# A change to a kernel

A Trainium2 kernel in Tile for eight cores. Each change is traced through the code before it is run; then its result is given, and at the end why.

## The inputs

From the reference program:

~~~python
kernel_name = 'mk_prb_d1_jaxref_r8_a74348'
~~~

The reference program's inputs, by name, type and shape, before any split over the cores:

~~~text
L0_attn_x: bfloat16 [8, 512, 128]
L0_attn_Wqkv: bfloat16 [384, 128]
L0_attn_bqkv: bfloat16 [384]
L0_attn_Wo: bfloat16 [128, 128]
L0_attn_bo: bfloat16 [128]
L0_ffn_Wqkv: bfloat16 [6, 128, 3072]
L0_ffn_q_scale: bfloat16 [6, 64]
L0_ffn_k_scale: bfloat16 [6, 64]
L0_ffn_Wo: bfloat16 [6, 1024, 128]
L0_ffn_ln_g: bfloat16 [6, 128]
L0_ffn_ln_b: bfloat16 [6, 128]
L0_ffn_W1: bfloat16 [6, 128, 682]
L0_ffn_b1: bfloat16 [6, 682]
L0_ffn_W2: bfloat16 [6, 341, 128]
L0_ffn_b2: bfloat16 [6, 128]
~~~

## The kernel

This version passes the check below. Parts that the changes do not touch are left out, as marked.

~~~python
import math
import numpy as np
import concourse.bass as bass
import concourse.tile as tile
from concourse import mybir
BF = mybir.dt.bfloat16
F32 = mybir.dt.float32
A = mybir.AluOpType
AF = mybir.ActivationFunctionType
NPBF = mybir.dt.np(BF)
DEPTH, NH, DH, S, D, NI = 6, 16, 64, 512, 128, 341
MB = [(0, 128), (128, 128), (256, 85)]
HT = 256
def input_shard_spec():
    return {"L0_attn_x": (("core_a", "core_b", "hbm"), None, None)}
def _tables():
    half = np.arange(0, DH, 2, dtype=np.float64)
    inv_freq = 1.0 / 10000.0 ** (half / DH)
    t = np.arange(S, dtype=np.float64)
    fr = t[:, None] * inv_freq[None, :]
    base = (half + 0.4 * DH) / (1.4 * DH)
    sc = base[None, :] ** ((t[:, None] - S // 2) / 16.0)
    cos, sin = np.cos(fr).T, np.sin(fr).T
    sc = sc.T
    tab = np.stack([cos * sc, sin * sc, cos / sc, sin / sc], 0)
    tab = np.concatenate([tab, tab, tab, tab], 1)
    return tab.astype(NPBF)
def _masks():
    p = np.arange(128)[:, None]
    i = np.arange(64)[None, :]
    m0 = np.where((p >= i) & (p <= i + 32), 0.0, -1e30)
    m1 = np.where((p >= i + 32) & (p <= i + 64), 0.0, -1e30)
    mf = np.where(p >= 32, m0, -1e30)
# ... lines 34 to 39 stand in the diff
    PS = bass.MemoryType.PSUM
    tabD = nc.inline_tensor(_tables(), name="rot_tables")
    maskD = nc.inline_tensor(_masks(), name="band_masks")
    identD = nc.inline_tensor(np.eye(128).astype(NPBF), name="ident_bf")
    identFD = nc.inline_tensor(np.eye(128).astype(np.float32), name="ident_f32")
    cenD = nc.inline_tensor((np.eye(128) - 1.0 / 128).astype(NPBF), name="center")
    e4 = np.zeros((128, 32), np.float32)
    for p in range(128):
        e4[p, p // 32::4] = 1.0
    e4D = nc.inline_tensor(e4.astype(NPBF), name="onehot_pair")
    bc = np.zeros((128, 4, 128), np.float32)
    for hg in range(4):
        for p in range(128):
            bc[32 * hg + p // 32, hg, p] = 1.0
    bcD = nc.inline_tensor(bc.astype(NPBF), name="onehot_bcast")
    oh = np.zeros((128, 4, 32), np.float32)
    for hg in range(4):
        oh[:, hg, hg::4] = 1.0
    ohD = nc.inline_tensor(oh.astype(NPBF), name="onehot_head")
    import contextlib
    st = contextlib.ExitStack()
    with st:
        cst = st.enter_context(tc.tile_pool(name="cst", bufs=1))
# ... lines 63 to 71 stand in the diff
        def act(*a, **k):
            return nc.scalar.activation(*a, **k)
# ... lines 74 to 80 stand in the diff
        ident = cst.tile([128, 128], BF, name="ident")
        nc.sync.dma_start(ident[:], identD[:, :])
        identF = cst.tile([128, 128], F32, name="identF")
        nc.sync.dma_start(identF[:], identFD[:, :])
        wqkv, wo, w1, w2 = [], [], [], []
        Wq, Wod, W1d, W2d = ins["L0_ffn_Wqkv"], ins["L0_ffn_Wo"], ins["L0_ffn_W1"], ins["L0_ffn_W2"]
        def load_layer(l, q=nc.sync):
            t = wp.tile([128, 3072], BF, name="wqkv_", tag="wqkv")
            for half in range(2):
                q.dma_start(t[:, 1024 * half:1024 * half + 1024].rearrange("p (h j) -> p h j", j=32),
                                  Wq[l][:, 0:2048].rearrange("p (h x j) -> p x h j", x=2, j=32)[:, half])
            q.dma_start(t[:, 2048:3072], Wq[l][:, 2048:3072])
            wqkv.append(t)
            t = wp.tile([128, 8, 128], BF, name="wo_", tag="wo")
            q.dma_start(t[:], Wod[l].rearrange("(p r) d -> r p d", r=128))
            wo.append(t)
            t = wp.tile([128, 682], BF, name="w1_", tag="w1")
            q.dma_start(t[:], W1d[l])
            w1.append(t)
            t = wp.tile([128, 3, 128], BF, name="w2_", tag="w2")
            q.dma_start(t[:, 0:2, :], W2d[l][0:256].rearrange("(m r) d -> r m d", r=128))
            q.dma_start(t[0:85, 2, :], W2d[l][256:341])
            w2.append(t)
        load_layer(0)
        tabs = cst.tile([128, 4, S], BF, name="tabs")
        nc.sync.dma_start(tabs[:], tabD[:, :, :].rearrange("k p t -> p k t"))
        vp = cst.tile([6, 13, 128], BF, name="vp")
        nc.vector.memset(vp[:], 0.0)
        qs, ks = ins["L0_ffn_q_scale"], ins["L0_ffn_k_scale"]
        for i, src in ((0, qs), (2, ks)):
            for half in range(2):
                nc.scalar.dma_start(vp[:, i + half, :].rearrange("l (g j) -> l g j", j=32),
                                    src[:, 32 * half:32 * half + 32].unsqueeze(1).to_broadcast([6, 4, 32]))
# ... lines 114 to 117 left out
        for m, (o, n) in enumerate(MB):
            nc.scalar.dma_start(vp[:, 7 + m, 0:n], b1[:, o:o + n])
            nc.scalar.dma_start(vp[:, 10 + m, 0:n], b1[:, NI + o:NI + o + n])
        masks = cst.tile([128, 2, 512], BF, name="masks")
        nc.sync.dma_start(masks[:], maskD[:, :, :].rearrange("k p t -> p k t"))
        e4t = cst.tile([128, 32], BF, name="e4t")
        nc.sync.dma_start(e4t[:], e4D[:, :])
        bct = cst.tile([128, 4, 128], BF, name="bct")
        nc.sync.dma_start(bct[:], bcD[:, :, :])
        oht = cst.tile([128, 4, 32], BF, name="oht")
        nc.sync.dma_start(oht[:], ohD[:, :, :])
        cen = cst.tile([128, 128], BF, name="cen")
        nc.sync.dma_start(cen[:], cenD[:, :])
        o128 = cst.tile([128, 128], BF, name="o128")
        nc.vector.memset(o128[:], 1.0 / 128)
        eps = cst.tile([128, 1], F32, name="eps")
        nc.vector.memset(eps[:], 1e-5)
        nb32 = cst.tile([128, 1], F32, name="nb32")
        nc.vector.memset(nb32[:], -32.0 * math.log(2.0))
        nb64 = cst.tile([128, 1], F32, name="nb64")
        nc.vector.memset(nb64[:], -64.0 * math.log(2.0))
        wm = cst.tile([128, 3, 128], BF, name="wm")
        nc.scalar.dma_start(wm[:], ins["L0_attn_Wqkv"][:, :].rearrange("(k p) d -> p k d", p=128))
        wom = cst.tile([128, 16, 32], BF, name="wom")
        nc.gpsimd.memset(wom[:], 0.0)
        nc.scalar.dma_start(wom[:, :, 0:8], ins["L0_attn_Wo"][:, :].rearrange("o (r e) -> o r e", e=8))
        bqk = cst.tile([128, 2, 16], BF, name="bqk")
        nc.gpsimd.memset(bqk[:], 0.0)
        bm = ins["L0_attn_bqkv"][:].rearrange("(r c) -> c r", c=24)
        for g in range(4):
            for i in range(2):
                with nc.allow_non_contiguous_dma(reason="small bias"):
                    nc.scalar.dma_start(bqk[32 * g:32 * g + 8, i, :], bm[8 * i:8 * i + 8, :])
        bv = cst.tile([128, 4, 8], BF, name="bv")
        bvs = ins["L0_attn_bqkv"][:].rearrange("(b g c) -> g b c", g=4, c=24)
        for g in range(4):
            nc.scalar.dma_start(bv[32 * g:32 * g + 32, :, :], bvs[g:g + 1, :, 16:24].to_broadcast([32, 4, 8]))
        bo = cst.tile([128, 1], BF, name="bo")
        nc.scalar.dma_start(bo[:], ins["L0_attn_bo"][:].unsqueeze(1))
        X = [cst.tile([128, S], F32, name=f"X{i}") for i in range(2)]
        xs = [cst.tile([128, S], BF, name=f"xs{i}") for i in range(2)]
# ... lines 159 to 165 stand in the diff
        for c in range(4):
            nc.vector.bn_stats(stt[:, c, :], xf[:, c, :])
            nc.vector.bn_aggr(mv[:, c, :], stt[:, c, :])
# ... lines 169 to 175 stand in the diff
            nc.tensor.transpose(pt[:, 0:128], xn[:, c, :], identF[:])
            nc.vector.tensor_copy(X[0][:, 128 * c:128 * c + 128], pt[:, 0:128])
        def shift_copy(Xt, xst, lo, hi):
            nc.vector.tensor_copy(xst[0:64, lo:hi], Xt[0:64, lo:hi])
            a = max(lo, 1)
            nc.vector.tensor_copy(xst[64:128, a:hi], Xt[64:128, a - 1:hi - 1])
        shift_copy(X[0], xs[0], 0, 256)
        shift_copy(X[0], xs[0], 256, 512)
        nc.vector.tensor_copy(xnT[:], X[0][:])
        pv_ = gen.tile([128, 13, 8], BF, name="pv_", tag="gen")
        for i in range(13):
            nc.tensor.transpose(pv_[:, i, 0:6], vp[:, i, :], ident[0:6, 0:6])
        vec = cst.tile([128, 13, 6], F32, name="vec")
        nc.vector.tensor_copy(vec[:], pv_[:, :, 0:6])
        lnb = cst.tile([128, 6], BF, name="lnb")
# ... lines 191 to 198 stand in the diff
                    nc.vector.tensor_scalar(t[:, 4 * k + half, :], tabs[:, 2 * k, :], vec[:, 2 * k + half, l:l + 1], None, A.mult)
                    nc.vector.tensor_scalar(t[:, 4 * k + 2 + half, :], tabs[:, 2 * k + 1, :], vec[:, 2 * k + half, l:l + 1],
                                            -1.0 if half else 1.0, A.mult, A.mult)
            rt.append(t)
            t = wp.tile([128, 682], BF, name="w1g_", tag="w1g")
            nc.vector.tensor_scalar(t[:], w1[l][:], vec[:, 4, l:l + 1], None, A.mult)
            w1g.append(t)
            pb = gen.tile([128, 6], F32, name="pb", tag="gen")
            for m, (o, n) in enumerate(MB):
                nc.tensor.matmul(pb[0:n, m:m + 1], lhsT=w1[l][:, o:o + n], rhs=lnb[:, l:l + 1], start=True, stop=True)
                nc.tensor.matmul(pb[0:n, 3 + m:4 + m], lhsT=w1[l][:, NI + o:NI + o + n], rhs=lnb[:, l:l + 1], start=True, stop=True)
            t = wp.tile([128, 6], F32, name="b1p_", tag="b1p")
            for m, (o, n) in enumerate(MB):
                nc.vector.tensor_tensor(t[0:n, m:6:3], pb[0:n, m:6:3], vec[0:n, 7 + m:13:3, l], A.add)
            b1p.append(t)
        K = [kp.tile([128, 2, 4, 32 + S], BF, name="K", tag="K") for i in range(2)]
        for t in K:
            nc.gpsimd.memset(t[:, :, :, 0:32], 0.0)
# ... lines 217 to 277 stand in the diff
                    else:
                        nc.gpsimd.dma_start(vs[0:32, :], vnat_prev[(l, c - 1)][96:128, :])
# ... lines 280 to 328 stand in the diff
                            for q in range(2):
                                for hh in range(2):
                                    pair = 2 * hg + q
                                    nc.tensor.matmul(po[64 * hh:64 * hh + 64, hg, q, :],
# ... lines 333 to 474 stand in the diff
            pt = gen.tile([128, 128], F32, name="ptf", tag="gen")
            nc.tensor.transpose(pt[:], attnT[:, 128 * c:128 * c + 128], identF[:])
            nc.vector.tensor_tensor(mine[:, c, :], pt[:], x_tok[:, c, :], A.add)
        every = kp.tile([128, 8, 512], BF, name="every", tag="K")
        with tc.collective(replica_groups=[list(range(8))], shared_outs=[every[:]], sems=1) as cc:
            (recv,) = cc.sems
            cc.remote_dma_broadcast_einops(every[:], mine[:].rearrange("p c d -> p (c d)"), remote_sem=recv, repeat="R p f -> S p R f")
            cc.wait_inc(recv, 16, acquire=[every[:]])
        nc.sync.dma_start(out.rearrange("b (c p) d -> p b c d", p=128), every[:].rearrange("p b (c d) -> p b c d", c=4))
~~~

## The check

Each version is built for the chip and then run in the instruction-level simulator with its race detector on. The run must end, and the outputs must be finite and agree with the reference within bounds. A version can fail by a data race, a semaphore race, a deadlock, NaN or inf, wrong values, a read of memory that it has not written, or a refusal by the build. The simulator fills memory that was never written with NaN and refuses most reads of bytes that still belong to an earlier tile. Tile gives a tile its slot at its first write; tiles of one tag take their slots in the order in which the code first writes them, while other ready work may be reordered; a deadlock over slots is found when the kernel is built.

## Change 1, to the kernel above

~~~diff
--- before.py
+++ after.py
@@ -34,6 +34,36 @@
     full = np.broadcast_to(np.stack([m0, m1], 1)[:, None], (128, 4, 2, 64))
     first = np.broadcast_to(np.stack([mf, m1], 1)[:, None], (128, 4, 2, 64))
     return np.stack([full, first], 0).reshape(2, 128, 512).astype(NPBF)
+class Op:
+    def __init__(self, eng, cost, deps=(), alloc=None, free=(), lat=0.0):
+        self.eng, self.cost, self.deps, self.alloc, self.free, self.lat = eng, cost, deps, alloc, free, lat
+        self.end = 0.0
+class Merger:
+    SYNC = 0.15
+    def __init__(self, caps):
+        self.eng = {}
+        self.slots = {k: [0.0] * n for k, n in caps.items()}
+    def start(self, op):
+        t = self.eng.get(op.eng, 0.0)
+        for d in op.deps:
+            t = max(t, d.end + self.SYNC)
+        if op.alloc:
+            pool, n = op.alloc
+            fr = sorted(self.slots[pool])
+            if len(fr) < n:
+                return None
+            t = max(t, fr[n - 1] + self.SYNC)
+        return t
+    def emit(self, op):
+        t = self.start(op)
+        if op.alloc:
+            pool, n = op.alloc
+            self.slots[pool] = sorted(self.slots[pool])[n:]
+        self.eng[op.eng] = t + op.cost
+        op.end = t + op.cost + op.lat
+        for d in op.free:
+            pool, n = d.alloc
+            self.slots[pool] += [op.end] * n
 def kernel(tc, ins, outs):
     nc = tc.nc
     out = outs[0]
@@ -63,9 +93,9 @@
         wp = st.enter_context(tc.tile_pool(name="wp", bufs=2))
         kp = st.enter_context(tc.tile_pool(name="kp", bufs=2))
         sb = st.enter_context(tc.tile_pool(name="sb", bufs=2))
-        sm = st.enter_context(tc.tile_pool(name="sm", bufs=2))
-        gen = st.enter_context(tc.tile_pool(name="gen", bufs=3, space=PS))
-        pss = st.enter_context(tc.tile_pool(name="pss", bufs=3, space=PS))
+        sm = st.enter_context(tc.tile_pool(name="sm", bufs=1))
+        gen = st.enter_context(tc.tile_pool(name="gen", bufs=4, space=PS))
+        pss = st.enter_context(tc.tile_pool(name="pss", bufs=2, space=PS))
         psm = st.enter_context(tc.tile_pool(name="psm", bufs=1, space=PS))
         small = psm.tile([128, 2, HT], F32, name="small")
         pnd = st.enter_context(tc.tile_pool(name="pnd", bufs=1, space=PS))
@@ -74,7 +104,7 @@
         def after(later, earlier):
             tc.add_manual_dep(later.ins, earlier.ins.name,
                               mybir.DependencyInfo(mybir.DependencyClass.NoSync, mybir.DependencyReason.DATA), reason="order")
-        drp = st.enter_context(tc.tile_pool(name="drp", bufs=4, space=bass.MemoryType.DRAM))
+        drp = st.enter_context(tc.tile_pool(name="drp", bufs=2, space=bass.MemoryType.DRAM))
         nc.scalar.preload_act_table_set("natural_log_exp_and_others")
         x_tok = cst.tile([128, 4, 128], BF, name="x_tok")
         nc.sync.dma_start(x_tok[:], ins["L0_attn_x"][0].rearrange("(c p) d -> p c d", p=128))
@@ -159,7 +189,7 @@
         xnT = cst.tile([128, S], BF, name="xnT")
         for t in xs:
             nc.vector.memset(t[64:128, 0:1], 0.0)
-        xf = sb.tile([128, 4, 128], F32, name="xf", tag="rd")
+        xf = sb.tile([128, 4, 128], F32, name="xf", tag="xf", bufs=2)
         nc.vector.tensor_copy(xf[:], x_tok[:])
         stt = sm.tile([128, 4, 6], F32, name="stt")
         mv = cst.tile([128, 4, 2], F32, name="mv")
@@ -169,7 +199,7 @@
         rs = cst.tile([128, 4], F32, name="rs")
         nc.scalar.activation(rs[:], mv[:, :, 1], AF.Ln, bias=eps[:])
         nc.scalar.activation(rs[:], rs[:], AF.Exp, scale=-0.5)
-        xn = sb.tile([128, 4, 128], F32, name="xn", tag="rd")
+        xn = sb.tile([128, 4, 128], F32, name="xn", tag="xf", bufs=2)
         for c in range(4):
             nc.vector.tensor_scalar(xn[:, c, :], xf[:, c, :], mv[:, c, 0:1], rs[:, c:c + 1], A.subtract, A.mult)
             pt = gen.tile([128, 512], F32, name="pt", tag="gen")
@@ -191,8 +221,6 @@
         nc.vector.tensor_copy(lnb[:], vec[:, 5, :])
         rt, w1g, b1p = [], [], []
         def prep_layer(l):
-            if l > 0:
-                load_layer(l, nc.gpsimd)
             t = wp.tile([128, 8, S], BF, name="rt_", tag="rt")
             for k in range(2):
                 for half in range(2):
@@ -217,61 +245,125 @@
         vnat_prev = {}
         def half_stream(hf):
             lo = HT * hf
+            T = lambda n: f"{n}{hf}"
+            dx0 = []
             for l in range(DEPTH):
-                W = wqkv[l]
                 xsl = xs[0]
                 Kt = K[l % 2]
+                Ks = Kt[:, :, :, 32 + lo:32 + lo + HT]
+                small_ = small[:, hf, :]
                 def table(k):
                     return rt[l][:, k:k + 2, lo:lo + HT].unsqueeze(2).to_broadcast([128, 2, 4, HT])
-                raws, rbs = [None, None], [None, None]
-                Ks = Kt[:, :, :, 32 + lo:32 + lo + HT]
-                qa = sb.tile([128, 2, 4, HT], BF, name="qa", tag="qa", bufs=2)
-                for kind in (1, 0):
-                    raw = sb.tile([128, 2, 4, HT], BF, name="raw", tag="raw", bufs=3)
-                    n2 = small[:, hf, :]
+                raw, rb, m2t = {}, {}, {}
+                evs = {0: [], 1: []}
+                def project(kind, j):
+                    if j == 0:
+                        raw[kind] = sb.tile([128, 2, 4, HT], BF, name="raw", tag=T("raw"), bufs=2)
+                    for half in range(2):
+                        p = Op("PE", 0.43, dx0, alloc=("gen", 1))
+                        yield p
+                        ps = gen.tile([128, 2, HT], F32, name="psqk", tag="gen")
+                        for i in range(2):
+                            col = 1024 * half + 512 * kind + 128 * (2 * j + i)
+                            nc.tensor.matmul(ps[:, i, :], lhsT=wqkv[l][:, col:col + 128], rhs=xsl[:, lo:lo + HT], start=True, stop=True)
+                        e = Op("ACT", 0.48, [p], free=[p])
+                        yield e
+                        act(raw[kind][:, half, 2 * j:2 * j + 2, :], ps[:], AF.Copy)
+                        evs[kind].append(e)
+                def square(kind, j, out):
+                    q = Op("DVE", 0.6, evs[kind][2 * j:2 * j + 2])
+                    yield q
+                    sq = sb.tile([128, 2, 2, HT], BF, name="sq", tag=T("sq"), bufs=2)
+                    nc.vector.tensor_tensor(sq[:], raw[kind][:, :, 2 * j:2 * j + 2, :], raw[kind][:, :, 2 * j:2 * j + 2, :], A.mult)
+                    n = Op("PE", 0.43, [q])
+                    yield n
+                    for half in range(2):
+                        for i in range(2):
+                            hg = 2 * j + i
+                            nc.tensor.matmul(small_[32 * hg:32 * hg + 32], lhsT=e4t[:], rhs=sq[:, half, i, :],
+                                             start=(half == 0), stop=(half == 1), tile_position=(0, 32 * hg), skip_group_check=True)
+                    out.append(n)
+                def norm(kind, deps, out):
+                    o1 = Op("DVE", 0.33, deps)
+                    yield o1
+                    n2s = sm.tile([128, HT], F32, name="n2s", tag=T("n2s"))
+                    nc.vector.tensor_scalar(n2s[:], small_, 1e-24, None, A.max)
+                    o2 = Op("ACT", 0.31 + 0.05 + 0.31, [o1])
+                    yield o2
+                    act(n2s[:], n2s[:], AF.Ln)
+                    rc = sm.tile([128, HT], BF, name="rc", tag=T("rc"))
+                    act(rc[:], n2s[:], AF.Exp, scale=-0.5)
+                    out += [o2, rc]
+                def spread(kind, o2, rc, out):
+                    rb[kind] = sb.tile([128, 4, HT], BF, name="rb", tag=T("rb"), bufs=2)
+                    ps_ = []
                     for j in range(2):
-                        for half in range(2):
-                            ps = gen.tile([128, 2, HT], F32, name="psqk", tag="gen")
-                            for i in range(2):
-                                col = 1024 * half + 512 * kind + 128 * (2 * j + i)
-                                nc.tensor.matmul(ps[:, i, :], lhsT=W[:, col:col + 128], rhs=xsl[:, lo:lo + HT], start=True, stop=True)
-                            act(raw[:, half, 2 * j:2 * j + 2, :], ps[:], AF.Copy)
-                        sq = sb.tile([128, 2, 2, HT], BF, name="sq", tag="sq", bufs=2)
-                        nc.vector.tensor_tensor(sq[:], raw[:, :, 2 * j:2 * j + 2, :], raw[:, :, 2 * j:2 * j + 2, :], A.mult)
-                        for half in range(2):
-                            for i in range(2):
-                                hg = 2 * j + i
-                                nc.tensor.matmul(n2[32 * hg:32 * hg + 32], lhsT=e4t[:], rhs=sq[:, half, i, :],
-                                                 start=(half == 0), stop=(half == 1), tile_position=(0, 32 * hg), skip_group_check=True)
-                    n2s = sm.tile([128, HT], F32, name="n2s")
-                    nc.vector.tensor_scalar(n2s[:], n2, 1e-24, None, A.max)
-                    act(n2s[:], n2s[:], AF.Ln)
-                    rc = sm.tile([128, HT], BF, name="rc")
-                    act(rc[:], n2s[:], AF.Exp, scale=-0.5)
-                    rb = sb.tile([128, 4, HT], BF, name="rb", tag="rb", bufs=3)
-                    for j in range(2):
+                        p = Op("PE", 0.43, [o2], alloc=("gen", 1))
+                        yield p
                         pb_ = gen.tile([128, 2, HT], F32, name="pb_", tag="gen")
                         for i in range(2):
                             nc.tensor.matmul(pb_[:, i, :], lhsT=bct[:, 2 * j + i, :], rhs=rc[:], start=True, stop=True)
-                        act(rb[:, 2 * j:2 * j + 2, :], pb_[:], AF.Copy)
-                    o = Ks if kind else qa[:]
-                    m2 = sb.tile([128, 2, 4, HT], BF, name="m2", tag="m2", bufs=2)
-                    nc.vector.tensor_tensor(o, raw[:], table(4 * kind), A.mult)
-                    nc.vector.tensor_tensor(m2[:], raw[:], table(4 * kind + 2), A.mult)
+                        ps_.append((p, pb_))
+                    for j, (p, pb_) in enumerate(ps_):
+                        e = Op("ACT", 0.48, [p], free=[p])
+                        yield e
+                        act(rb[kind][:, 2 * j:2 * j + 2, :], pb_[:], AF.Copy)
+                        out.append(e)
+                qa = None
+                def rot_mul(kind, o):
+                    r = Op("DVE", 1.13, evs[kind])
+                    yield r
+                    nc.vector.tensor_tensor(o, raw[kind][:], table(4 * kind), A.mult)
+                    r = Op("DVE", 1.13)
+                    yield r
+                    m2t[kind] = sb.tile([128, 2, 4, HT], BF, name="m2", tag=T("m2"), bufs=1)
+                    nc.vector.tensor_tensor(m2t[kind][:], raw[kind][:], table(4 * kind + 2), A.mult)
+                def rot_add(kind, o):
+                    r = Op("DVE", 1.2)
+                    yield r
                     for half in range(2):
-                        nc.vector.tensor_tensor(o[:, half], o[:, half], m2[:, 1 - half], A.add)
-                    nc.vector.tensor_tensor(o, o, rb[:].unsqueeze(1).to_broadcast([128, 2, 4, HT]), A.mult)
-                    yield
-                vns, vss = [], []
+                        nc.vector.tensor_tensor(o[:, half], o[:, half], m2t[kind][:, 1 - half], A.add)
+                def rot_norm(kind, o, deps, out):
+                    r = Op("DVE", 1.13, deps)
+                    yield r
+                    nc.vector.tensor_tensor(o, o, rb[kind][:].unsqueeze(1).to_broadcast([128, 2, 4, HT]), A.mult)
+                    out.append(r)
+                n2k, nk, n2q, nq, rbk, rbq, Kd, Qd = [], [], [], [], [], [], [], []
+                yield from project(1, 0)
+                yield from project(1, 1)
+                yield from square(1, 0, n2k)
+                yield from square(1, 1, n2k)
+                yield from norm(1, n2k, nk)
+                yield from project(0, 0)
+                yield from rot_mul(1, Ks)
+                yield from spread(1, nk[0], nk[1], rbk)
+                yield from project(0, 1)
+                yield from square(0, 0, n2q)
+                yield from square(0, 1, n2q)
+                yield from norm(0, n2q, nq)
+                yield from rot_add(1, Ks)
+                yield from rot_norm(1, Ks, rbk, Kd)
+                yield from spread(0, nq[0], nq[1], rbq)
+                qa = sb.tile([128, 2, 4, HT], BF, name="qa", tag=T("qa"), bufs=1)
+                yield from rot_mul(0, qa[:])
+                vns, vss, vd = [], [], []
                 for cc in range(HT // 128):
                     c = lo // 128 + cc
-                    vn = sb.tile([128, 1024], BF, name="vn", tag="vn", bufs=4)
+                    vn = sb.tile([128, 1024], BF, name="vn", tag=T("vn"), bufs=3)
+                    es = []
                     for j in range(2):
+                        p = Op("PE", 0.43, dx0, alloc=("gen", 1))
+                        yield p
                         pv = gen.tile([128, 512], F32, name="psv", tag="gen")
                         nc.tensor.matmul(pv[:], lhsT=xsl[:, 128 * c:128 * c + 128],
-                                         rhs=W[:, 2048 + 512 * j:2560 + 512 * j], start=True, stop=True)
+                                         rhs=wqkv[l][:, 2048 + 512 * j:2560 + 512 * j], start=True, stop=True)
+                        e = Op("ACT", 0.48, [p], free=[p])
+                        yield e
                         act(vn[:, 512 * j:512 * j + 512], pv[:], AF.Copy)
-                    vs = sb.tile([128, 1024], BF, name="vs", tag="vs", bufs=3)
+                        es.append(e)
+                    d = Op("POOL", 2.0, es, lat=2.0)
+                    yield d
+                    vs = sb.tile([128, 1024], BF, name="vs", tag=T("vs"), bufs=2)
                     nc.gpsimd.dma_start(vs[32:128, :], vn[0:96, :])
                     if c == 0:
                         nc.gpsimd.memset(vs[0:32, :], 0.0)
@@ -280,49 +372,68 @@
                     vnat_prev[(l, c)] = vn
                     vns.append(vn)
                     vss.append(vs)
-                yield
-                att = sb.tile([128, 8, HT], BF, name="att", tag="att", bufs=2)
-                pT = sb.tile([128, 2, 4, 4, 2, 64], BF, name="pT", tag="pT", bufs=2)
-                dn = small[:, hf, :]
+                    vd.append(d)
+                yield from rot_add(0, qa[:])
+                yield from rot_norm(0, qa[:], rbq, Qd)
+                pT = sb.tile([128, 2, 4, 4, 2, 64], BF, name="pT", tag=T("m2"), bufs=1)
+                ex = []
                 for cc in range(2):
                     c = lo // 128 + cc
                     for gp in range(2):
+                        gs = (2 * gp, 2 * gp + 1)
+                        m = Op("PE", 0.86, alloc=("ss", 2))
+                        yield m
                         sss = {}
-                        for g in (2 * gp, 2 * gp + 1):
+                        for g in gs:
                             ss = pss.tile([128, 4, 2, 64], F32, name="ss", tag="ss")
                             nc.tensor.matmul(ss[:].rearrange("p a b t -> p (a b t)"), lhsT=ident[:],
                                              rhs=masks[:, 1 if c == 0 else 0, :], start=True, stop=False, skip_group_check=True)
                             sss[g] = ss
+                        q = Op("PE", 0.95, Qd + Kd)
+                        yield q
                         for hg in range(4):
                             for j in range(2):
                                 k0 = 128 * c + 32 * j
                                 q0 = 128 * cc + 64 * j
                                 for half in range(2):
-                                    for g in sss:
+                                    for g in gs:
                                         nc.tensor.matmul(sss[g][:, hg, j, :], lhsT=Kt[32 * g:32 * g + 32, half, hg, k0:k0 + 128],
                                                          rhs=qa[32 * g:32 * g + 32, half, hg, q0:q0 + 64],
                                                          start=False, stop=(half == 1), tile_position=(32 * g, 0), skip_group_check=True)
-                        for g in sss:
+                        e = Op("ACT", 0.96, [q], free=[m])
+                        yield e
+                        for g in gs:
                             act(pT[:, cc, g], sss[g][:], AF.Exp, scale=8.0)
-                    yield
+                        ex.append(e)
+                n = Op("PE", 0.86, ex)
+                yield n
                 for hg in range(4):
                     for g in range(4):
                         cg = 64 * (g % 2) + 32 * (g // 2)
-                        nc.tensor.matmul(dn[cg:cg + 32].rearrange("p (c t) -> p c t", c=2), lhsT=oht[:, hg, :], rhs=pT[:, :, g, hg].rearrange("p c j t -> p c (j t)"),
+                        nc.tensor.matmul(small_[cg:cg + 32].rearrange("p (c t) -> p c t", c=2), lhsT=oht[:, hg, :], rhs=pT[:, :, g, hg].rearrange("p c j t -> p c (j t)"),
                                          start=(hg == 0), stop=(hg == 3), tile_position=(0, cg), skip_group_check=True)
-                dl = sm.tile([128, HT], F32, name="dl")
-                act(dl[:], dn, AF.Ln, scale=2.0 ** -32)
-                dx = sm.tile([128, HT], BF, name="dx")
+                a_ = Op("ACT", 0.26 + 0.05 + 0.4, [n])
+                yield a_
+                dl = sm.tile([128, HT], F32, name="dl", tag=T("dl"))
+                act(dl[:], small_, AF.Ln, scale=2.0 ** -32)
+                dx = sm.tile([128, HT], BF, name="dx", tag=T("dx"))
                 act(dx[:], dl[:], AF.Exp, scale=-1.0, bias=nb32[:])
-                dd = drp.tile([128, HT], BF, name="dd")
+                w = Op("SP", 0.55, [a_], lat=2.0)
+                yield w
+                dd = drp.tile([128, HT], BF, name="dd", tag=T("dd"))
                 nc.sync.dma_start(dd[:, :], dx[:])
-                rd = sb.tile([128, 2, 4, HT], BF, name="rd", tag="rd", bufs=2)
+                r = Op("SP", 1.1, [w], lat=2.0)
+                yield r
+                rd = sb.tile([128, 2, 4, HT], BF, name="rd", tag=T("qa"), bufs=1)
                 for hh in range(2):
                     src = dd[64 * hh:64 * hh + 64, :].rearrange("(o q x) t -> o q (x t)", o=1, q=2)[:, :, 0:4 * HT]
                     nc.sync.dma_start(rd[64 * hh:64 * hh + 64].rearrange("p q a t -> p q (a t)"), src.to_broadcast([64, 2, 4 * HT]))
-                yield
+                att = sb.tile([128, 8, HT], BF, name="att", tag=T("raw"), bufs=2)
+                ad = []
                 for cc in range(HT // 128):
                     for j in range(2):
+                        p = Op("PE", 0.48, [r, vd[cc]], alloc=("ss", 1))
+                        yield p
                         po = pss.tile([128, 4, 2, 64], F32, name="po", tag="ss")
                         vt = vns[cc] if j else vss[cc]
                         for hg in range(4):
@@ -333,142 +444,265 @@
                                                      lhsT=vt[:, 128 * pair + 64 * hh:128 * pair + 64 * hh + 64],
                                                      rhs=pT[:, cc, 2 * q + hh, hg, j, :],
                                                      start=True, stop=True, tile_position=(0, 64 * hh), skip_group_check=True)
+                        e = Op("DVE", 0.6, [p], free=[p])
+                        yield e
                         t0 = 128 * cc + 64 * j
                         nc.vector.tensor_tensor(att[:, :, t0:t0 + 64].rearrange("p (a q) t -> p q a t", q=2),
                                                 po[:].rearrange("p a q t -> p q a t"), rd[:, :, :, t0:t0 + 64], A.mult)
-                yield
+                        ad.append(e)
+                pwo = Op("PE", 1.7, ad, alloc=("gen", 1))
+                yield pwo
                 pw = gen.tile([128, HT], F32, name="pw", tag="gen")
                 for pair in range(8):
                     nc.tensor.matmul(pw[:], lhsT=wo[l][:, pair, :], rhs=att[:, pair, :], start=(pair == 0), stop=(pair == 7))
                 Xa, Xb = X[0], X[1]
+                x1 = Op("DVE", 0.75, [pwo], free=[pwo])
+                yield x1
                 nc.vector.tensor_tensor(Xb[:, lo:lo + HT], pw[:], Xa[:, lo:lo + HT], A.add)
                 xf_ = xs[1]
                 shift_copy(Xb, xf_, lo, lo + HT)
+                plo = Op("PE", 0.22, [x1], alloc=("gen", 1))
+                yield plo
                 pl = gen.tile([128, 2, HT], F32, name="pl", tag="gen")
                 nc.tensor.matmul(pl[:, 0, :], lhsT=cen[:], rhs=xf_[:, lo:lo + HT], start=True, stop=True)
-                sq2 = sm.tile([128, HT], BF, name="sq2")
+                o = Op("ACT", 0.27, [plo])
+                yield o
+                sq2 = sm.tile([128, HT], BF, name="sq2", tag=T("sq2"))
                 act(sq2[:], pl[:, 0, :], AF.Square)
+                o = Op("PE", 0.22, [o])
+                yield o
                 nc.tensor.matmul(pl[:, 1, :], lhsT=o128[:], rhs=sq2[:], start=True, stop=True)
-                lv = sm.tile([128, HT], F32, name="lv")
+                o = Op("ACT", 0.7, [o])
+                yield o
+                lv = sm.tile([128, HT], F32, name="lv", tag=T("lv"))
                 act(lv[:], pl[:, 1, :], AF.Ln, bias=eps[:])
-                rv = lv
-                act(rv[:], lv[:], AF.Exp, scale=-0.5)
-                xh = sm.tile([128, HT], BF, name="xh")
-                nc.vector.tensor_tensor(xh[:], pl[:, 0, :], rv[:], A.mult)
-                yield
-                hT = sb.tile([128, 3, HT], BF, name="hT", tag="hT", bufs=2)
+                act(lv[:], lv[:], AF.Exp, scale=-0.5)
+                o = Op("DVE", 0.33, [o], free=[plo])
+                yield o
+                xh = sm.tile([128, HT], BF, name="xh", tag=T("xh"))
+                nc.vector.tensor_tensor(xh[:], pl[:, 0, :], lv[:], A.mult)
+                po_ = Op("PE", 1.28, [o], alloc=("gen", 3))
+                yield po_
+                hT = sb.tile([128, 3, HT], BF, name="hT", tag=T("hT"), bufs=1)
                 ph = [gen.tile([128, 2, HT], F32, name="ph", tag="gen") for _ in range(3)]
                 gate = [ph[0][:, 0, :], ph[0][:, 1, :], ph[1][:, 0, :]]
                 val = [ph[2][:, 0, :], ph[2][:, 1, :], ph[1][:, 1, :]]
                 for base, dst in ((NI, gate), (0, val)):
-                    for m, (o, n) in enumerate(MB):
-                        nc.tensor.matmul(dst[m][0:n], lhsT=w1g[l][:, base + o:base + o + n], rhs=xh[:], start=True, stop=True)
-                for m, (o, n) in enumerate(MB):
-                    gl = sm.tile([128, HT], BF, name="gl", bufs=3)
-                    gi_ = act(gl[0:n, :], gate[m][0:n], AF.Gelu, bias=b1p[l][0:n, 3 + m:4 + m])
-                    nc.vector.scalar_tensor_tensor(hT[0:n, m, :], val[m][0:n], b1p[l][0:n, m:m + 1], gl[0:n, :], A.add, A.mult)
-                pre = nc.scalar.preload_act_table_set("natural_log_exp_and_others")
-                after(pre, gi_)
+                    for m, (o_, n) in enumerate(MB):
+                        nc.tensor.matmul(dst[m][0:n], lhsT=w1g[l][:, base + o_:base + o_ + n], rhs=xh[:], start=True, stop=True)
+                g_ = Op("ACT", 1.28 + 1.1, [po_], lat=0.0)
+                yield g_
+                gls = []
+                for m, (o_, n) in enumerate(MB):
+                    gl = sm.tile([128, HT], BF, name="gl", tag=T("gl"), bufs=3)
+                    act(gl[0:n, :], gate[m][0:n], AF.Gelu, bias=b1p[l][0:n, 3 + m:4 + m])
+                    gls.append(gl)
+                pre = Op("ACT", 1.28)
+                yield pre
+                nc.scalar.preload_act_table_set("natural_log_exp_and_others")
+                o = Op("DVE", 1.2, [g_], free=[po_])
+                yield o
+                for m, (o_, n) in enumerate(MB):
+                    nc.vector.scalar_tensor_tensor(hT[0:n, m, :], val[m][0:n], b1p[l][0:n, m:m + 1], gls[m][0:n, :], A.add, A.mult)
+                p2o = Op("PE", 0.64, [o], alloc=("gen", 1))
+                yield p2o
                 p2 = gen.tile([128, HT], F32, name="p2", tag="gen")
-                for m, (o, n) in enumerate(MB):
+                for m, (o_, n) in enumerate(MB):
                     nc.tensor.matmul(p2[:], lhsT=w2[l][0:n, m, :], rhs=hT[0:n, m, :], start=(m == 0), stop=(m == 2))
+                o = Op("DVE", 0.8, [p2o], free=[p2o])
+                yield o
                 nc.vector.scalar_tensor_tensor(Xa[:, lo:lo + HT], p2[:], vec[:, 6, l:l + 1], Xb[:, lo:lo + HT], A.add, A.add)
                 if l < DEPTH - 1:
                     shift_copy(Xa, xs[0], lo, lo + HT)
-                yield
+                dx0 = [o]
         attnT = cst.tile([128, S], F32, name="attnT")
         def main_attn():
             wT = cst.tile([128, 16, 24], BF, name="wT")
             for k in range(3):
-                pt = gen.tile([128, 128], BF, name="ptb", tag="gen")
+                p = Op("PE", 0.11, alloc=("ss", 1))
+                yield p
+                pt = pss.tile([128, 128], BF, name="ptb", tag="ss")
                 nc.tensor.transpose(pt[:], wm[:, k, :], ident[:])
+                yield Op("DVE", 0.2, [p], free=[p])
                 nc.vector.tensor_copy(wT[:].rearrange("p r c -> p (r c)")[:, 128 * k:128 * k + 128], pt[:])
-            wqp = sb.tile([128, 2, 16, 32], BF, name="wqp", tag="vs", bufs=3)
+            wqp = cst.tile([128, 2, 16, 32], BF, name="wqp")
             nc.gpsimd.memset(wqp[:], 0.0)
+            yield Op("DVE", 0.4)
             for i in range(2):
                 nc.vector.tensor_copy(wqp[:, i, :, 0:8], wT[:, :, 8 * i:8 * i + 8])
             xv = xnT[:].rearrange("p (a g t) -> p g a t", g=4, t=32)
             qk = [cst.tile([128, 4, 16, 32], BF, name=f"qkm{i}") for i in range(2)]
             for i in range(2):
                 for r8 in range(4):
+                    p = Op("PE", 0.5, alloc=("ss", 1))
+                    yield p
                     ps = pss.tile([128, 4, 128], F32, name="pmq", tag="ss")
                     for r in range(4):
                         for g in range(4):
                             nc.tensor.matmul(ps[32 * g:32 * g + 32, r, :], lhsT=wqp[:, i, 4 * r8 + r, :], rhs=xv[:, g],
                                              start=True, stop=True, tile_position=(0, 32 * g), skip_group_check=True)
+                    yield Op("DVE", 0.6, [p], free=[p])
                     nc.vector.tensor_tensor(qk[i][:, :, 4 * r8:4 * r8 + 4, :].rearrange("p a r t -> p r a t"),
                                             ps[:].rearrange("p r (a t) -> p r a t", t=32),
                                             bqk[:, i, 4 * r8:4 * r8 + 4].unsqueeze(2).unsqueeze(3).to_broadcast([128, 4, 4, 32]), A.add)
             vm = cst.tile([128, 16, 4, 32], BF, name="vm")
             nc.gpsimd.memset(vm[:], 0.0)
+            p = Op("PE", 1.8, alloc=("ss", 1))
+            yield p
             ps = pss.tile([128, 16, 4, 8], F32, name="pmv", tag="ss")
             for h in range(16):
                 for rho in range(4):
                     nc.tensor.matmul(ps[32 * rho:32 * rho + 32, h], lhsT=xnT[:, 32 * h:32 * h + 32],
                                      rhs=wT[:, rho:16:4, 16:24], start=True, stop=True, tile_position=(0, 32 * rho), skip_group_check=True)
+            yield Op("DVE", 0.6, [p], free=[p])
             nc.vector.tensor_tensor(vm[:, :, :, 0:8], ps[:], bv[:].unsqueeze(1).to_broadcast([128, 16, 4, 8]), A.add)
             ones32 = cst.tile([128, 32], BF, name="ones32")
-            nc.vector.memset(ones32[:], 1.0)
+            nc.gpsimd.memset(ones32[:], 1.0)
             woT = cst.tile([128, 16, 128], BF, name="woT")
             for r4 in range(4):
+                p = Op("PE", 0.5, alloc=("ss", 1))
+                yield p
                 pt = pss.tile([128, 4, 128], F32, name="pmw", tag="ss")
                 for r in range(4):
                     for g in range(4):
                         nc.tensor.matmul(pt[32 * g:32 * g + 32, r, :], lhsT=wom[:, 4 * r4 + r, :], rhs=ident[:],
                                          start=True, stop=True, tile_position=(0, 32 * g), skip_group_check=True)
+                yield Op("DVE", 0.6, [p], free=[p])
                 nc.vector.tensor_copy(woT[:, 4 * r4:4 * r4 + 4, :], pt[:])
             bof = cst.tile([128, 1], F32, name="bof")
             nc.vector.tensor_copy(bof[:], bo[:])
             vals = cst.tile([128, 4, 16, 32], BF, name="vals")
-            yield
             vflat = vals[:].rearrange("p a r t -> p a (r t)")
+            nd_done = []
             for a in range(4):
                 for qh in range(2):
                     nd = pnd.tile([128, 2, 256], F32, name="nd", tag="nd")
+                    lastn = None
+                    pend = []
+                    def numden():
+                        g, h, b2, e, pe = pend.pop(0)
+                        n = Op("PE", 0.86, [e])
+                        yield n
+                        for j in range(2):
+                            b = 2 * b2 + j
+                            nc.tensor.matmul(nd[32 * g:32 * g + 32, 0, :], lhsT=vm[:, h, b, :], rhs=pe[:, j, :], start=(b == 0), stop=False,
+                                             tile_position=(0, 32 * g), skip_group_check=True)
+                            nc.tensor.matmul(nd[32 * g:32 * g + 32, 1, :], lhsT=ones32[:], rhs=pe[:, j, :], start=False, stop=(b == 3),
+                                             tile_position=(0, 32 * g), skip_group_check=True)
+                        return n
                     for g in range(4):
                         h = 4 * a + g
                         qv = qk[0][32 * g:32 * g + 32, a, 8 * qh:8 * qh + 8, :].rearrange("p r t -> p (r t)")
                         for b2 in range(2):
+                            p = Op("PE", 0.43, alloc=("ss", 1))
+                            yield p
                             s_ = pss.tile([128, 2, 256], F32, name="pms", tag="ss")
                             for j in range(2):
                                 b = 2 * b2 + j
                                 nc.tensor.matmul(s_[:, j, :], lhsT=qk[1][32 * g:32 * g + 32, a, 4 * b:4 * b + 4, :].rearrange("p r t -> p (r t)"),
                                                  rhs=qv, start=True, stop=True, tile_position=(32 * g, 0))
+                            e = Op("ACT", 0.48, [p], free=[p])
+                            yield e
                             pe = sb.tile([128, 2, 256], BF, name="pe", tag="pe", bufs=3)
                             act(pe[:], s_[:], AF.Exp, scale=1.0 / math.sqrt(8.0))
-                            for j in range(2):
-                                b = 2 * b2 + j
-                                nc.tensor.matmul(nd[32 * g:32 * g + 32, 0, :], lhsT=vm[:, h, b, :], rhs=pe[:, j, :], start=(b == 0), stop=False,
-                                                 tile_position=(0, 32 * g), skip_group_check=True)
-                                nc.tensor.matmul(nd[32 * g:32 * g + 32, 1, :], lhsT=ones32[:], rhs=pe[:, j, :], start=False, stop=(b == 3),
-                                                 tile_position=(0, 32 * g), skip_group_check=True)
-                            yield
+                            pend.append((g, h, b2, e, pe))
+                            if len(pend) > 1:
+                                lastn = yield from numden()
+                    while pend:
+                        lastn = yield from numden()
+                    o = Op("ACT", 0.75, [lastn])
+                    yield o
                     l_ = sm.tile([128, 256], F32, name="l_", bufs=1)
                     act(l_[:], nd[:, 1, :], AF.Ln, scale=2.0 ** -64)
                     act(l_[:], l_[:], AF.Exp, scale=-1.0, bias=nb64[:])
+                    yield Op("DVE", 0.33, [o])
                     nc.vector.tensor_tensor(vflat[:, a, 256 * qh:256 * qh + 256], nd[:, 0, :], l_[:], A.mult)
             for g in range(4):
+                p = Op("PE", 0.9)
+                yield p
                 pg = pnd.tile([128, 4, 32], F32, name="pg", tag="nd")
                 for r in range(16):
                     nc.tensor.matmul(pg[:], lhsT=woT[32 * g:32 * g + 32, r, :], rhs=vals[32 * g:32 * g + 32, :, r, :],
                                      start=(r == 0), stop=(r == 15), tile_position=(32 * g, 0))
+                yield Op("DVE", 0.2, [p])
                 nc.vector.tensor_scalar(attnT[:].rearrange("p (a g t) -> p g a t", g=4, t=32)[:, g], pg[:], bof[:], None, A.add)
-        NSTEP = 9
+        def prep_stream():
+            for l in range(1, DEPTH):
+                d = Op("POOL", 8.0, lat=4.0)
+                yield d
+                load_layer(l, nc.gpsimd)
+                t = wp.tile([128, 8, S], BF, name="rt_", tag="rt")
+                for k in range(2):
+                    for half in range(2):
+                        yield Op("DVE", 0.54)
+                        nc.vector.tensor_scalar(t[:, 4 * k + half, :], tabs[:, 2 * k, :], vec[:, 2 * k + half, l:l + 1], None, A.mult)
+                        nc.vector.tensor_scalar(t[:, 4 * k + 2 + half, :], tabs[:, 2 * k + 1, :], vec[:, 2 * k + half, l:l + 1],
+                                                -1.0 if half else 1.0, A.mult, A.mult)
+                rt.append(t)
+                yield Op("DVE", 0.31, [d])
+                t = wp.tile([128, 682], BF, name="w1g_", tag="w1g")
+                nc.vector.tensor_scalar(t[:], w1[l][:], vec[:, 4, l:l + 1], None, A.mult)
+                w1g.append(t)
+                p = Op("PE", 0.5, [d], alloc=("gen", 1))
+                yield p
+                pb = gen.tile([128, 6], F32, name="pb", tag="gen")
+                for m, (o, n) in enumerate(MB):
+                    nc.tensor.matmul(pb[0:n, m:m + 1], lhsT=w1[l][:, o:o + n], rhs=lnb[:, l:l + 1], start=True, stop=True)
+                    nc.tensor.matmul(pb[0:n, 3 + m:4 + m], lhsT=w1[l][:, NI + o:NI + o + n], rhs=lnb[:, l:l + 1], start=True, stop=True)
+                yield Op("DVE", 0.3, [p], free=[p])
+                t = wp.tile([128, 6], F32, name="b1p_", tag="b1p")
+                for m, (o, n) in enumerate(MB):
+                    nc.vector.tensor_tensor(t[0:n, m:6:3], pb[0:n, m:6:3], vec[0:n, 7 + m:13:3, l], A.add)
+                b1p.append(t)
         prep_layer(0)
-        sa, sb_, sm_ = half_stream(0), half_stream(1), main_attn()
-        LAG = 4
-        if True:
-            for i in range(NSTEP * DEPTH + LAG):
-                if i % NSTEP == NSTEP // 2 and i // NSTEP + 1 < DEPTH:
-                    prep_layer(i // NSTEP + 1)
-                next(sa, None)
-                if i >= LAG:
-                    next(sb_, None)
-                if i >= 3:
-                    next(sm_, None)
-            for s_ in (sa, sb_, sm_):
-                for _ in s_:
-                    pass
+        mg = Merger({"gen": 4, "ss": 2})
+        streams = {"A": half_stream(0), "B": half_stream(1), "M": main_attn(), "P": prep_stream()}
+        NL = 91
+        LAGN = NL // 2
+        NM = 249
+        cnt = {k: 0 for k in streams}
+        pend = {}
+        held = {k: 0 for k in streams}
+        def allowed(k):
+            n = cnt[k]
+            if held[k]:
+                return True
+            bdone = "B" not in streams
+            if k == "A":
+                if n % NL == 0 and n > 0 and len(b1p) <= n // NL:
+                    return False
+                return bdone or n + 12 < cnt["B"] + NL
+            if k == "B":
+                return "A" not in streams or n + LAGN <= cnt["A"]
+            if k == "M":
+                return "A" not in streams or n * NL * (DEPTH - 1) <= cnt["A"] * NM
+            return bdone or cnt["B"] >= NL * (len(b1p) - 1)
+        with tc.manual_schedule():
+            for k in list(streams):
+                if k == "P":
+                    pend[k] = next(streams[k])
+                else:
+                    pend[k] = next(streams[k])
+            while streams:
+                best = None
+                for k in streams:
+                    if not allowed(k):
+                        continue
+                    t = mg.start(pend[k])
+                    if t is None:
+                        continue
+                    t += {"A": 0.0, "B": 0.0, "M": 0.3, "P": 0.6}[k]
+                    if best is None or t < best[0]:
+                        best = (t, k)
+                assert best is not None, (cnt, {k: (v.eng, v.alloc) for k, v in pend.items()}, mg.slots)
+                k = best[1]
+                mg.emit(pend[k])
+                held[k] += (1 if pend[k].alloc else 0) - len(pend[k].free)
+                cnt[k] += 1
+                try:
+                    pend[k] = next(streams[k])
+                except StopIteration:
+                    del streams[k], pend[k]
         mine = cst.tile([128, 4, 128], BF, name="mine")
         nc.vector.tensor_tensor(attnT[:], attnT[:], X[0][:], A.add)
         for c in range(4):
~~~

### Trace

1. The diff, in order.
 - `Op` and `Merger` are added: plain Python bookkeeping of engine time and pool counts.
 - Pools: `sm` goes to bufs 1, `gen` from 3 to 4, `pss` from 3 to 2, `drp` from 4 to 2.
 - `xf` and `xn` move to tag `xf`; `prep_layer` no longer loads weights.
 - `half_stream` becomes a fine-grained generator with tags per half; `m2`/`pT`, `qa`/`rd` and `raw`/`att` share tags.
 - `main_attn`: `ptb` moves to `pss`, `wqp` to `cst`, the `ones32` memset to GpSimd; `numden` trails by one step.
 - `prep_stream` is new. A merge loop under `tc.manual_schedule()` replaces the step loop, and the `after(pre, gi_)` edge goes.

2. PSUM space. `gen` 4, `pss` 2, `small` 1 and `nd` 1 make 8 banks, which is exactly what the Trainium skill's PSUM page gives. Every tile is at most 2 KiB: `pmv` is 16·4·8·4 = 2048 bytes.

3. SBUF space per partition, in bytes padded to 32.
 - `cst`: constants through `bo` 15168; `X`, `xs`, `xnT` 7168; `mv`, `rs`, `vec`, `lnb` 416; `attnT` 2048; `wT` 768; `wqp` 2048; `qkm` 8192; `vm` 4096; `ones32` 64; `woT` 4096; `bof` 32; `vals` 4096; `mine` 1024. Sum 49216.
 - `wp`: 2·(6144+2048+1376+768+8192+1376+32) = 39872. `kp`: 2·8704 = 17408.
 - `sb` per half: raw 8192, sq 4096, rb 4096, m2/pT 8192, qa 4096, vn 6144, vs 4096, hT 1536 = 40448. Two halves 80896; with `pe` 3072 and `xf` 4096, 88064.
 - `sm`: 2·6656 + 96 + 1024 = 14432.
 - Total 208992, against about 208 KiB = 212992 (the Trainium skill, SBUF page). It fits with about 3,800 bytes left, provided lines 114 to 117, left out, add no large tile.

4. Do the counters match the generators? Per layer: project 16, square 8, norm 4, rot_mul 4, spread 8, rot_add and rot_norm 4, V 10, scores 12, then n, a_, w, r 4, po 8, pwo through xh 7, FFN 6. The sum is 91, equal to `NL = 91`. `main_attn`: 6+1+16+2+8 = 33, plus 8·(16+8+2) = 208, plus 8 = 249, equal to `NM`.

5. Can the merge loop hit its assert? A is held back when cntA+12 ≥ cntB+91, so cntA ≥ cntB+79; then B's test `n + LAGN <= cnt["A"]` (45) holds. At cntA=91, A needs `len(b1p)` 2; P is allowed at cntB ≥ 0. At cntA=182, A needs 3; the lead limit means cntB ≥ 104 and P asks for 91. M depends on A alone and is free once A ends. Any stream that holds a `gen` or `ss` bank is `held` and therefore allowed.
 Hold-and-wait: only `spread` holds one `gen` bank while asking for another. Two streams in it hold 2 of 4; beside a `po_` holding 3, the latter continues to its DVE op and frees. For `ss`, the `m` op takes 2 at once and nobody asks while holding. No cycle.

6. Do the real slots follow that bookkeeping? Code behind an op runs just after `mg.emit`, by `next`, so emission order is code order. `psqk`, `psv`, `pb_`, `pw`, `p2`, `pb`: one allocation each, with the freeing op's code being the last reader. `pl` is freed at the `xh` product, its last reader; `ph` at the DVE op that follows the Gelus. `ss` is freed after both Exps, `po` after its product. Each new tile's first write therefore comes after the last access of the tile it replaces.

7. Shared SBUF tags.
 - `m2`, bufs 1: kind 1 is written in `rot_mul(1)`, last read in `rot_add(1)`, before `rot_mul(0)`; kind 0 ends in `rot_add(0)`, before the first Exp into `pT`; `pT` ends at the last `po`, before the next layer.
 - `qa`/`rd`, bufs 1: `qa` ends at the scores, `rd` is written after and ends at the `att` products.
 - `raw`/`att`, bufs 2: `att` replaces `raw[1]`, finished at `rot_mul(1)`. The next layer's `raw[1]` replaces `raw[0]`; its `raw[0]` replaces `att`, read by `pw` earlier.
 - `n2s`, `rc`, bufs 1: `rc` of kind 1 is read in `spread(1)`, issued before `norm(0)`.
 All close in program order.

8. Do halves A and B share bits in the bank of `small`? Each `start=True` clears the bank in its quadrant. In `square`, all four matmuls follow one yield, and in the denominator all 16 do; each quadrant's group opens and closes with no matmul of the other half between. TensorE completes matmuls in program order, by the Trainium skill's TensorE page. `norm(1)` reads `small_` before `square(0)` writes it. A DVE or ACT read of one half against a PE write of the other is in one tensor, whose same-bank pairs Tile serializes.

9. Cross-half reads. B's `shift_copy` takes column 255 of `Xb` at B index 79; A has issued that since B trails by 45. A rewrites it at index 170; its `pwo` at 169 demands 181 < cntB+91, cntB ≥ 91. For `Xa`, A's rewrite at index 181 follows `p2o` at 180, which needs cntB ≥ 102, beyond B's read at 90. B's `vnat_prev[(l, 1)]` is written by A at about index 50 and its slot among three goes only to layer l+2. K alternates by layer, and A leads by less than one. All read the intended layer.

10. Weights. `load_layer(2)` reuses layer 0's slots when cntB ≥ 91, so every layer-0 reader of both halves has been issued. DVE waiting for that DMA waits only for earlier code; no cycle. A checks `b1p` before entering a layer, and `b1p` is appended last.

11. `nd`: `start=(b == 0)` on the numerator, then `start=False` on the denominator columns, whose bits are clear, so they are overwritten. `numden` keeps order (b2 = 0, then 1, per g); `while pend` drains before Ln. `pe` needs two of three slots. `wqp` is memset, then columns 0:8 of its last axis filled; GpSimd memsets touch SBUF only.

12. Without the `after` edge, could an Exp of the other half run under the Gelu table? By the Trainium skill's ScalarE page a load is put before every activation that needs one; only time is at stake.

13. Forecast: no fault was met. The riskiest access is B's read of column 255 beside A's next rewrite, closed by `n + 12 < cnt["B"] + NL`. The remaining doubt is the margin of about 3,800 bytes and `tc.manual_schedule()` itself. The version is expected to pass.

Verdict before the run: it passes the check (chance of passing: 82 in 100).

### Result

The version passed the check.

## Why change 1 passed

A near version deadlocked:

~~~text
concourse.bass_interp.DeadlockException: Deadlock detected!
Tile every_6488 (needed by I-6490, InstRemoteDMABroadcastHostgenTriggerAnt from kernel.py::713) is waiting for a slot of tag 'K' of pool 'kp' (bufs=2); all of that tag's slots are held by K_261, K_262.
Tile xn_221 (needed by I-222, InstTensorScalarPtr from kernel.py::204) is waiting for a slot of tag 'xf' of pool 'sb' (bufs=1); all of that tag's slots are held by xf_206.
If the tiles on a line above must be live at the same time, raise bufs= for their tag or give some of them another tag.
[cut]
~~~

From that version to this one:

~~~diff
--- before.py
+++ after.py
@@ -190,5 +190,5 @@
         for t in xs:
             nc.vector.memset(t[64:128, 0:1], 0.0)
-        xf = sb.tile([128, 4, 128], F32, name="xf", tag="xf", bufs=1)
+        xf = sb.tile([128, 4, 128], F32, name="xf", tag="xf", bufs=2)
         nc.vector.tensor_copy(xf[:], x_tok[:])
         stt = sm.tile([128, 4, 6], F32, name="stt")
@@ -200,5 +200,5 @@
         nc.scalar.activation(rs[:], mv[:, :, 1], AF.Ln, bias=eps[:])
         nc.scalar.activation(rs[:], rs[:], AF.Exp, scale=-0.5)
-        xn = sb.tile([128, 4, 128], F32, name="xn", tag="xf", bufs=1)
+        xn = sb.tile([128, 4, 128], F32, name="xn", tag="xf", bufs=2)
         for c in range(4):
             nc.vector.tensor_scalar(xn[:, c, :], xf[:, c, :], mv[:, c, 0:1], rs[:, c:c + 1], A.subtract, A.mult)
~~~

The place where the near version breaks is the layer-norm start. `xf` and `xn` share tag `xf`, and `nc.vector.tensor_scalar(xn[:, c, :], xf[:, c, :], ...)` reads one while it writes the other. All four trips read `xf`, so `xf` is still needed after the first write to `xn`. Two slots must be live together, and `bufs=2` on both `tile()` calls provides them. Two tiles of 2048 bytes cost 4096 bytes.

The near version differs only there, with `bufs=1`. Its message says `xn_221`, needed by I-222 (`InstTensorScalarPtr`), waits for a slot of tag `xf` held by `xf_206`. That slot is freed only after the last read of `xf`, which lies in instructions that themselves write `xn`: a cycle. The deciding rule, that a tile takes its slot at first write and waits while the tag's slots are held, comes from the check's text and this message.

The line about `every_6488` waiting for tag `K`, held by `K_261` and `K_262`, is likely a consequence: the K readers come after `xn` in the code and cannot finish.

The rest holds as traced: `held` lets a stream that owns a `gen` or `ss` slot go on, and the other shared tags are reused only after their last readers in code order.

On a chip. No chip run of this version is shown, and a pass in the simulator leaves that open.

The trace in hindsight. No step decided the place the near run exposes. Step 1 names tag `xf` and step 3 counts its 4096 bytes, but step 7's list of shared tags leaves it out, and step 13 puts the riskiest access at column 255. Apart from one number in step 5, the other reasons hold.

Step 5 is false in "the lead limit means cntB ≥ 104". At index 180 the test `n + 12 < cnt["B"] + NL` asks for 102; index 181 passes by `held`, and at 182 the `b1p` test comes first. So 102 is guaranteed, still above the 91 that P asks for.

Step 3's sum, 208992 with about 3,800 left, rested on left-out lines. The pass settles that everything fits and that `tc.manual_schedule()` builds here.

To carry over. When a change moves tiles to a new tag or alters `bufs`, check for each tag whether one instruction reads an old tile while first writing a new one: both then need a slot at once.
